# A change to a kernel

A Trainium2 kernel in raw Bass. Each change is traced through the code before it is run; then its result is given, and at the end why.

## The inputs

From the reference program:

~~~python
kernel_name = 'mk_flamingo_gated_d1_seqx_r4_f0c29f'
~~~

The reference program's inputs, by name, type and shape:

~~~text
x: float32 [64, 128, 512]
ctx_2048: float32 [64, 128, 512]
g_xattn: float32 [1]
g_ffn: float32 [1]
L0_xattn_Wh: float32 [4, 128, 128]
L0_xattn_wg_w: float32 [512, 512]
L0_xattn_wo_w: float32 [512, 512]
L0_xattn_gn_gamma: float32 [512]
L0_xattn_gn_beta: float32 [512]
L0_ffn_gate_w: float32 [1408, 512]
L0_ffn_up_w: float32 [1408, 512]
L0_ffn_down_w: float32 [512, 1408]
L0_ffn_gate_s: float32 [1408]
L0_ffn_up_s: float32 [1408]
L0_ffn_down_s: float32 [512]
~~~

## The kernel

This version passes the check below. Parts that the changes do not touch are left out, as marked.

~~~python
import numpy as np
import concourse.bass as bass
from concourse import mybir
from contextlib import ExitStack
B, S, D, H, HD, NI = 64, 128, 512, 4, 128, 11
INTER = NI * 128
NG = B // 4
LATE = B - 6
NS = 8
NP = (NG - NS) // 2
UP = 256.0
SEMAPHORES = (
    ["xt0", "xt1", "xt2", "whr", "whr2", "wgr0", "wgr1", "wgr2", "wgr3", "cols", "rows", "dec", "wor", "dld", "outb", "lowld", "vld"]
# ... lines 14 to 20 stand in the diff
    + ["sand", "opt", "opl", "oplp", "hsl", "u2", "c12", "c21", "c22", "ha", "hb"]
    + ["G", "tbx", "tbw", "tb2", "z", "v", "w", "lows", "o", "wo", "gm", "um", "dn"]
    + ["tbxh", "tbwh", "tb2h", "scaledhi", "whhi", "cthf", "zhi", "vev", "wev", "vhi", "wohi", "tg", "si", "hhi"]
    + ["st", "mv", "xn", "tbxe", "tbwe", "tb2e", "scaledlo", "whlo", "ctlf", "zlo", "acc", "and", "xlo", "lowm"]
    + ["ad", "ahi", "alo", "flag", "vlo", "wolo", "nm", "nr", "aff", "wm", "wylo", "wyb", "x2b", "x1", "st2", "mv2", "nm2", "xn2", "ds", "h", "hlo"]
    + ["mass", "bound", "lim"]
    + ["oe", "of", "gs", "top", "topd", "all", "inv", "dpk", "dmv"])
class Program:
    def __init__(self, engine, s):
        self.engine, self.s, self.seen = engine, s, {}
    def wait_ge(self, name, value):
        if self.seen.get(name, 0) < value:
            self.seen[name] = value
            self.engine.wait_ge(self.s[name], value)
# ... lines 35 to 39 left out
def ctl(g, h):
    return 4 * g + h - 1
def first_step(q):
# ... lines 43 to 51 stand in the diff
    return len(PARTS) * m + n + 1
def slot_free(p, n):
    g, j = divmod(n, 15)
# ... lines 55 to 58 left out
def gated_layer(nc, x, x_t, ctx_t, wh, wh_t, wg, wo, gate_t, up_t, down_t, cols, rows, decay, eye, out):
    f32, f32r, u32, i32 = mybir.dt.float32, mybir.dt.float32r, mybir.dt.uint32, mybir.dt.int32
    f16, bf16, u16 = mybir.dt.float16, mybir.dt.bfloat16, mybir.dt.uint16
# ... lines 62 to 65 left out
    with stack:
# ... lines 67 to 72 left out
        def lower(ap):
            return ap.bitcast(f16)[:, 0::2]
# ... lines 75 to 78 left out
        def over(name, base, kib, shape, dt=f32):
            return nc.alloc_sbuf_tensor_at(name, shape, dt, offset=at[base] + int(1024 * kib))
        gate = placed("gate", [128, 4, INTER])
        up = placed("up", [128, 4, INTER])
        xreg = placed("xreg", [128, NI * 512], f32r)
        wgs = [over(f"wgs{i}", "xreg", 8 * i, [128, 4, 512], f16) for i in range(2)]
        gs_ = [over(f"gs{i}", "xreg", 16 + 2 * i, [128, 4, 128], f16) for i in range(2)]
# ... lines 86 to 88 left out
        tbuf = misc[:, 0:1024].rearrange("p (t n) -> p t n", t=2)
        for i in range(2):
            placed(f"wyt{i}", [128, 4, 256])
        wyt = [over(f"wy_part{i}", f"wyt{i}", 0, [128, 4, 256], f16) for i in range(2)]
        turned = [placed(f"turned{i}", [128, 4, 256]) for i in range(2)]
        wh_first = [turned[0][:, 2 * i:2 * i + 2, :].rearrange("p k (h n) -> p (k h) n", h=2) for i in range(2)]
        down = over("down", "xreg", 0, [128, NI, 512])
# ... lines 96 to 98 left out
        reg = placed("reg", [128, 84 * 256], f32r)
        def part(kib, n, **dims):
            v = reg[:, 256 * kib:256 * kib + n * int(np.prod(list(dims.values())))]
            names = list(dims)
            return v.rearrange(f"p ({' '.join(names)} n) -> p {' '.join(names)} n", **dims)
        xnt = [[over(f"xnt{b}{i}", "reg", 16 * b + 8 * i, [128, 4, 512], f16) for i in range(2)] for b in range(2)]
# ... lines 105 to 107 left out
        def wh_and_z(q, h, b):
            at = 8192 + 512 * q + 128 * h
            apart = 1024 + 1536 * q + 384 * h + 128 * b
# ... lines 111 to 117 stand in the diff
        wos = [[over(f"wos{i}{k}", "reg", 4 + 8 * i + k, [128, 512], f16)[:, :] for k in range(4)] for i in range(2)]
        vs_first = [part(36 + 4 * i, 512, b=2) for i in range(2)]
        wyt_first = [over(f"wyt_first{i}", "reg", 32 + 2 * i, [128, 4, 128], f16) for i in range(2)]
# ... lines 121 to 154 left out
        sums = [over(f"sums{i}", "wyt0", 12 * i, [128, 6, 4, 128]) for i in range(2)]
        lowacc = over("lowacc", "nbuf", 0, [128, 768], u32)
        tops = over("tops", "nbuf", 0, [128, 128, 6])
        units = [("gate", 4 * i) for i in range(11)] + [("reg", 68 + 4 * i) for i in range(3)]
        oper = [[over(f"op{i}{part}", *units[2 * i + part], [128, 2, 512], f16) for part in range(2)] for i in range(7)]
        fa = over("fa", "reg", 44, [128, 2, 4, 256])
        fb = over("fb", "reg", 60, [128, 2, 4, 256])
        hall = over("hall", "reg", 0, [128, NI, 1024])
        hsp = [[over(f"hsp{b}{part}", "wyt0", 11 * b + 5.5 * part, [128, NI, 128], f16) for part in range(2)] for b in range(2)]
        down_later = [over(f"down_later{i}", *place, [128, 2, 512], bf16)
                      for i, place in enumerate((("gate", 6), ("gate", 14), ("gate", 22), ("gate", 30), ("gate", 38), ("reg", 78)))]
        wbuf = [over(f"wbuf{i}", *place, [128, 2, 7, 128]) for i, place in enumerate((("reg", 52), ("raw", 0), ("xr", 0)))]
        p1b = [over(f"p1b{i}", "xn", 2 * i, [128, 512]) for i in range(2)]
        p5b = [over(f"p5b{i}", "misc", 2 * i, [128, 512]) for i in range(2)]
        u2b = over("u2b", "reg", 80, [128, 512])
        c12b = over("c12b", "reg", 82, [128, 512])
# ... lines 171 to 173 left out
        po = stack.enter_context(nc.psum_tensor("po", [128, 2, 2, 256], f32))
        ptb = stack.enter_context(nc.psum_tensor("ptb", [128, 4, 128], f32))
        pyb = stack.enter_context(nc.psum_tensor("pyb", [128, 512], f32))
# ... lines 177 to 183 stand in the diff
        x1_s = nc.dram_tensor("x1_scratch", [128, B, D], f32, kind="Internal").ap()
        x_v = x
# ... lines 186 to 189 left out
        chunks = [(src[128 * k:128 * k + 128, :], dst[:, k, :])
                  for first in range(2) for src, dst in ((gate_t, gate), (up_t, up)) for k in (first, first + 2)]
        G1, G2, U2, S1, S2, S3, S4 = range(7)
# ... lines 193 to 230 left out
        def wyt_of(t):
            if t in (1, 3):
                return wyt_first
            return [w[:, :, 128 * (t % 2):128 * (t % 2) + 128] for w in wyt]
        def wt_of(q):
            return xbuf[:, :, :].rearrange("p t (k n) -> p (t k) n", n=256) if q == 1 else raw[:, 2:4, :].rearrange("p t (k n) -> p (t k) n", n=256)
        def tile_of(pair, t):
# ... lines 238 to 243 stand in the diff
        block = stack.enter_context(nc.Block())
        @block.sync
        def _(e):
# ... lines 247 to 286 left out
            def w_load(q):
                if q == 0:
                    p.wait_ge("ctlo", ctl(NG - 1, 3))
                elif q == 1:
                    p.wait_ge("sst", 64)
                    p.wait_ge("sand", 16)
# ... lines 293 to 299 stand in the diff
            def down_load(i):
                if i == 0:
# ... lines 302 to 305 left out
                e.dma_start(down[:, 3 * i:min(3 * i + 3, NI), :], down_t[rows, :].rearrange("(i p) n -> p i n", p=128)).then_inc(s["dld"], 16)
# ... lines 307 to 324 left out
            def out_store(q):
                p.wait_ge("of", 2 * q + 2)
# ... lines 327 to 335 stand in the diff
            def sums_store(u):
                k, half = divmod(u, 2)
                j0, j1 = ((0, 6), (6, 11))[half]
                p.wait_ge("sadd", 4 * u + 4)
                e.dma_start(ws_s[j0:j1, :, k, S1:S4 + 1, :].rearrange("j p o n -> p j (o n)"),
                            sums[u % 2][:, 0:j1 - j0, :, :].rearrange("p j o n -> p j (o n)")).then_inc(s["sst"], 16)
            def weights_copy(o, k):
                src, first = {G1: (gate, 0), G2: (gate, 2), U2: (up, 2)}[o]
# ... lines 344 to 362 stand in the diff
                if n == 1:
                    p.wait_ge("wylo", B // 2 - 2)
                    p.wait_ge("vlo", B // 2)
                if n == 2:
                    p.wait_ge("x1s0", 16 * (B // 4))
# ... lines 368 to 373 stand in the diff
                if q < 2 * NS + 4:
                    p.wait_ge("wo", B)
# ... lines 376 to 378 left out
                blocks_in(x2_s[q], to[:, q % 2, :, :], "x2l")
            def blocks_in(scratch, dst, name):
                src = scratch.rearrange("t (u r) (c a j) -> a r c (t u) j", u=4, c=4, a=4)
                for a in range(4):
                    to = dst[32 * a:32 * a + 32, :, :].rearrange("r c (x j) -> r c x j", j=32)
# ... lines 384 to 396 stand in the diff
            e.dma_start(xr[:, 2, :], x_v[:, 2, :]).then_inc(s["xt1"], 16)
            e.dma_start(xr[:, 3, :], x_v[:, 3, :]).then_inc(s["xl1"], 16)
# ... lines 399 to 421 left out
            for g in range(1, NG):
# ... lines 423 to 433 left out
                if not more:
                    p.wait_ge("xlo", xsplit(B // 2 - 1, 1))
                    w_load(0)
                    v_load(1)
                    w_load(1)
# ... lines 439 to 475 left out
            for g in range(NS):
                for step in range(15):
                    if step == 0 and g:
                        out_store(2 * g - 1)
# ... lines 480 to 490 stand in the diff
                        if piece == 12:
                            x2_out(q)
                            x1_store(q)
                        if piece == 3:
                            y_out(q)
# ... lines 496 to 512 stand in the diff
                            for q in range(4):
                                pair_in(2 * NS + q)
# ... lines 515 to 519 left out
            for m in range(NP):
                q = 2 * NS + 4 * m
                for j in range(NI):
# ... lines 523 to 528 left out
                    if n and j and n + 2 < NI * NP:
                        weights_in(n + 2)
                    if j == NI - 1 and m + 1 < NP:
                        weights_in(n + 3)
                    if j in (2, 4, 6, 8) and m + 1 < NP:
# ... lines 534 to 539 left out
            p.wait_ge("of", B - 1)
            e.dma_start(out_v[:, B - 2, :], xr[:, 6, :]).then_inc(s["outb"], 16)
            p.wait_ge("of", B)
# ... lines 543 to 547 left out
        def _(e):
            p = Program(e, s)
            def xt_hi(t):
                p.wait_ge("tbx", t + 1)
                e.copy(xt_to(t, 0), bank_x(t)).then_inc(s["tbxh"])
            def x_hi(u, half):
# ... lines 554 to 556 left out
                e.copy(unit_to(u, 0, half), unit(u, half)).then_inc(s["tbxh"])
            def ct_hi(g, h):
# ... lines 559 to 561 left out
                e.copy(ct[g % 2][0][:, h, :], raw[:, h, :]).then_inc(s["cthf"])
            def z_hi(n):
                p.wait_ge("z", n + 1)
                e.copy(zt[:, 0, n % 4, :], pz[n % 2]).then_inc(s["zhi"])
            def ct_first(h):
                p.wait_ge(f"ct{h // 2}", 16)
                e.copy(ct[0][0][:, h, :], raw[:, h, :]).then_inc(s["cthf"])
# ... lines 569 to 578 left out
            def v_out(t):
# ... lines 580 to 584 left out
                e.copy(tmp[:, 2 + t % 2, :].rearrange("p (h n) -> p h n", h=4), ps[t % 2][:, :, 0, :]).then_inc(s["vev"])
# ... lines 586 to 598 left out
            def v_hi(q):
# ... lines 600 to 606 left out
                e.copy(vs_of(q)[0], raw[:, 0:2, :]).then_inc(s["vhi"])
# ... lines 608 to 623 left out
            def affine(dst, src):
                for k in range(4):
                    last = e.activation(dst[:, k, :], src[:, k, :], ACT.Identity, bias=gb[:, 1, k:k + 1], scale=gb[:, 0, k:k + 1])
                last.then_inc(s["aff"])
            def y_affine(t):
                p.wait_ge("inv", 5)
                p.wait_ge("tbw", t + 1)
                if t >= 2:
                    p.wait_ge("wm", t - 1)
# ... lines 633 to 639 stand in the diff
                    p.wait_ge("v", B)
                elif t:
                    p.wait_ge("wo", t - 1)
                e.copy(wyt_of(t)[0][:, :, :], tile_of(wt_of(t // 2), t)).then_inc(s["tbwh"])
# ... lines 644 to 652 left out
            def x2_hi(t):
                p.wait_ge("tb2", t + 1)
                e.copy(x2_to(t, 0), bank_y(t)).then_inc(s["tb2h"])
# ... lines 656 to 666 stand in the diff
                    p.wait_ge("w", B)
                e.copy(hid[0][m % 11], tmp[:, m % 3, :]).then_inc(s["hhi"])
            def operand_hi(m, k):
# ... lines 670 to 674 left out
                if k == 0:
                    p.wait_ge("x2l", 64 * (2 * NS + 4 * m + 2))
                if k >= 3:
                    p.wait_ge("opt", 4 * m + {T1: 1, T3: 2, T2: 3, T4: 4}[o])
                e.copy(split(o, 0), before_split(o)).then_inc(s["oph"])
            def p1_copy(n):
# ... lines 681 to 683 left out
                e.copy(p1b[n % 2][:, :], bank_p1[n % 2]).then_inc(s["p1c"])
            def p5_copy(n):
# ... lines 686 to 688 left out
                e.copy(p5b[n % 2][:, :], bank_p5[n % 2]).then_inc(s["p5c"])
# ... lines 690 to 701 left out
            def split_hi(m, part):
# ... lines 703 to 707 left out
                else:
                    p.wait_ge("wo", B)
                    p.wait_ge("wylo", B // 2 - 2)
                    p.wait_ge("tb2e", 2 + 2 * NS)
                    p.wait_ge("x2s", 16 * (B // 2 - 2))
                e.copy(hsp[t % 2][0][:, i0:i1, :], hall[:, i0:i1, 128 * i:128 * i + 128]).then_inc(s["hsh"])
            def down_pack(i):
# ... lines 715 to 718 left out
                e.copy(down_first[:, 3 * i:min(3 * i + 3, NI), :], down[:, 3 * i:min(3 * i + 3, NI), :].bitcast(bf16)[:, :, 1::2]).then_inc(s["dpk"])
# ... lines 720 to 750 left out
            e.copy(whs[:, 0, :, :], wh_first[1]).then_inc(s["whhi"])
# ... lines 752 to 905 left out
        def _(e):
# ... lines 907 to 917 left out
            def norm(t):
# ... lines 919 to 922 left out
                e.tensor_scalar(xn[:, t % 2, :], xr[:, t % 4, :], mv[:, t % 8, 0:1], rs[:, t % 8:t % 8 + 1],
                                ALU.subtract, ALU.mult).then_inc(s["xn"])
            def xt_lo(t):
                p.wait_ge("tbxh", t + 1)
                e.tensor_tensor(xt_to(t, 1), bank_x(t), xt_to(t, 0), ALU.subtract).then_inc(s["tbxe"])
# ... lines 928 to 937 left out
            def z_lo(n):
                p.wait_ge("zhi", n + 1)
                e.tensor_tensor(zt[:, 1, n % 4, :], pz[n % 2], f(zt[:, 0, n % 4, :]), ALU.subtract).then_inc(s["zlo"])
            def power_above(of, src, done):
                e.tensor_scalar(lim[:, of:of + 1].bitcast(u32), src, 0x7F800000, 0x00800000, ALU.bitwise_and, ALU.bitwise_or).then_inc(s["lim"])
                p.wait_ge("lim", done + 1)
                e.reciprocal(lim[:, of + 1:of + 2], lim[:, of:of + 1]).then_inc(s["lim"])
# ... lines 945 to 956 left out
            def wg_lo(k):
                p.wait_ge("scaledhi", k + 2)
                e.scalar_tensor_tensor(wgs[1][:, k, :], tmp[:, k, :], lim[:, 5:6], wgs[0][:, k, :], ALU.mult, ALU.subtract).then_inc(s["scaledlo"])
# ... lines 960 to 966 left out
            def scale_tops():
                p.wait_ge("cols", 16)
                scales = colsb[:, 0:2 * NI].rearrange("p (c i) -> p c i", c=2)
                affine = colsb[:, 2 * NI + 2:2 * NI + 10].rearrange("p (c k) -> p c k", c=2)
                e.scalar_tensor_tensor(mags[:, :, :], scales, -1.0, scales, ALU.mult, ALU.max).then_inc(s["all"])
# ... lines 972 to 974 left out
                e.scalar_tensor_tensor(gb[:, :, :], affine, -1.0, affine, ALU.mult, ALU.max).then_inc(s["all"])
# ... lines 976 to 978 left out
                e.scalar_tensor_tensor(gb[:, 0, :], gb[:, 0, :], D ** 0.5, gb[:, 1, :], ALU.mult, ALU.add).then_inc(s["all"])
                p.wait_ge("all", 22)
                e.tensor_tensor(gb[:, 0, :], gb[:, 0, :], wo_lim[:, 0, :], ALU.mult).then_inc(s["all"])
# ... lines 982 to 986 left out
            def scale_powers():
# ... lines 988 to 990 left out
                e.scalar_tensor_tensor(inv[:, 0:2], inv[:, 4:6], 4.0, inv[:, 6:8], ALU.mult, ALU.mult).then_inc(s["all"])
                e.tensor_scalar(inv[:, 10:11], inv[:, 8:9], inv[:, 9:10], lim[:, 4:5], ALU.mult, ALU.mult).then_inc(s["all"])
                p.wait_ge("all", 27)
                e.tensor_tensor(inv[:, 2:3], inv[:, 0:1], inv[:, 1:2], ALU.mult).then_inc(s["all"])
# ... lines 995 to 998 left out
                e.tensor_scalar(inv[:, 11:12], inv[:, 10:11], D * 2.0 ** -14, None, ALU.mult).then_inc(s["all"])
# ... lines 1000 to 1004 left out
                affine = colsb[:, 2 * NI + 2:2 * NI + 10].rearrange("p (c k) -> p c k", c=2)
                factors = wo_lim[:, 0:1, :].broadcast_to((128, 2, 4))
                e.scalar_tensor_tensor(gb[:, :, :], affine, inv[:, 13:14], factors, ALU.mult, ALU.mult).then_inc(s["inv"])
# ... lines 1008 to 1022 left out
            def low_sums(u, quarter):
                p.wait_ge("sadd", 4 * u + 4)
                n = (768, 640)[u % 2]
                low_bits(sums[u % 2][:, :, :, :].rearrange("p j o n -> p (j o n)")[:, n * quarter:n * quarter + n], "sand")
            def v_lo(q):
                p.wait_ge("vhi", q + 1)
                e.tensor_tensor(vs_of(q)[1], raw[:, 0:2, :], f(vs_of(q)[0]), ALU.subtract).then_inc(s["vlo"])
# ... lines 1030 to 1035 left out
            def wo_lo(k):
                p.wait_ge("wohi", 2 * k + 2)
                e.scalar_tensor_tensor(wos[1][k], wo_from(k), wo_lim[:, 1, k:k + 1], wos[0][k], ALU.mult, ALU.subtract).then_inc(s["wolo"])
# ... lines 1039 to 1045 left out
            def y_normal(t):
# ... lines 1047 to 1050 left out
                e.tensor_scalar(nbuf[:, t % 2, :].rearrange("p (a n) -> p a n", a=2), po[:, :, t % 2, :],
                                mv[:, t % 8, 0:1], rs[:, t % 8:t % 8 + 1], ALU.subtract, ALU.mult).then_inc(s["nr"])
            yb_read = [("vst1", 16 * (B // 2))]
            def y_blocks(t):
                p.wait_ge("nr", t + 1)
                if t >= 6:
                    p.wait_ge("wys", 16 * (t // 2 - 2))
                else:
                    p.wait_ge("alo", 1)
                e.transpose(tbuf[:, t % 2, :], nbuf[:, t % 2, :]).then_inc(s["wyb"])
            def wy_mul(t):
                p.wait_ge("aff", t + 1)
                p.wait_ge(f"wl{t // 2 % 2}", 16)
                wt = tile_of(wt_of(t // 2), t)
                e.tensor_tensor(wt, wt, tile_of(turned[0], t), ALU.mult).then_inc(s["wm"])
# ... lines 1066 to 1072 stand in the diff
                                ALU.subtract).then_inc(s["tbwe"])
            def x1(t):
                p.wait_ge("wo", t + 1)
                p.wait_ge(f"xa{t // 2 % 2}", 16 * (t // 4 + 1))
                p.wait_ge("inv", 6)
                e.scalar_tensor_tensor(xr[:, t % 4, :], py(t), tgx[:, 0:1], xr[:, t % 4, :], ALU.mult, ALU.add).then_inc(s["x1"])
# ... lines 1079 to 1083 left out
            def norm2(t):
# ... lines 1085 to 1089 left out
                e.tensor_scalar(xn[:, t % 2, :], xr[:, t % 4, :], mv2[:, t % 8, 0:1], rs2[:, t % 8:t % 8 + 1],
                                ALU.subtract, ALU.mult).then_inc(s["xn2"])
            def x2_lo(t):
                p.wait_ge("tb2h", t + 1)
                e.tensor_tensor(x2_to(t, 1), bank_y(t), x2_to(t, 0), ALU.subtract).then_inc(s["tb2e"])
            def x2_blocks(t):
                p.wait_ge("xn2", t + 1)
                if t >= 6:
                    p.wait_ge("x2s", 16 * (t // 2 - 2))
# ... lines 1099 to 1105 stand in the diff
                p.wait_ge("opl", 5 * m + 1)
                if k >= 2:
                    p.wait_ge("oplp", 2 * m + k - 1)
                p.wait_ge("opt", 4 * m + k)
                p.wait_ge("x2l", 64 * (2 * NS + 4 * m + 2))
                e.tensor_tensor(dst, x, y, ALU.subtract).then_inc(s["opt"])
            def operand_lo(m, k):
                o = (A1, B2, A2, T1, T2, T3, T4)[k]
                p.wait_ge("oph", 7 * m + k + 1)
                e.tensor_tensor(split(o, 1), before_split(o), split(o, 0), ALU.subtract).then_inc(s["oplp" if k in (1, 2) else "opl"])
# ... lines 1116 to 1132 left out
            def prepare(m, stage):
                if stage == 0:
                    operand_lo(m, 0)
                    combine(m, 0)
                if stage == 1:
# ... lines 1138 to 1140 left out
                if stage == 2:
# ... lines 1142 to 1144 left out
                if stage == 3:
# ... lines 1146 to 1176 left out
            def hidden_of(n, src, gates, half, name):
                j = n % NI
                p.wait_ge("dmv", 6)
                e.scalar_tensor_tensor(hall[:, j, 512 * half:512 * half + 512], src, colsb[:, NI + j:NI + j + 1], gates,
                                       ALU.mult, ALU.mult).then_inc(s[name])
# ... lines 1182 to 1192 left out
            def hidden(g, j):
# ... lines 1194 to 1197 left out
                e.scalar_tensor_tensor(tmp[:, m % 3, :], banks[2 * (n % 2) + 1], colsb[:, NI + j:NI + j + 1], tmp[:, m % 3, :],
                                       ALU.mult, ALU.mult).then_inc(s["h"])
            def finish(t):
# ... lines 1201 to 1203 left out
                e.tensor_tensor(yb, down_bank(t), ds[:, :], ALU.mult).then_inc(s["oe"])
# ... lines 1205 to 1207 left out
                e.tensor_tensor(xr[:, 4 + t % 4, :], xr[:, 4 + t % 4, :], yb, ALU.add).then_inc(s["of"])
# ... lines 1209 to 1224 left out
            e.scalar_tensor_tensor(gs_[1][:, :, :].rearrange("p h n -> p (h n)"), banks[0], lim[:, 1:2],
                                   gs_[0][:, :, :].rearrange("p h n -> p (h n)"), ALU.mult, ALU.subtract).then_inc(s["scaledlo"])
# ... lines 1227 to 1235 left out
            e.tensor_tensor(whs[:, 1, :, :], wh_first[1], f(whs[:, 0, :, :]),
                            ALU.subtract).then_inc(s["whlo"])
# ... lines 1238 to 1310 left out
            e.scalar_tensor_tensor(xr[:, 7, :].rearrange("p (h n) -> p h n", h=4), acc, lim[:, 0:1],
                                   xr[:, 3, :].rearrange("p (h n) -> p h n", h=4), ALU.mult, ALU.mult).then_inc(s["ad"])
            p.wait_ge("ad", 1)
            e.scalar_tensor_tensor(xr[:, 7, :], xr[:, 7, :], -1.0, xr[:, 7, :], ALU.mult, ALU.max).then_inc(s["ad"])
# ... lines 1315 to 1317 left out
            e.scalar_tensor_tensor(a_sb[1][:, :], xr[:, 7, :], 1.0, f(a_sb[0][:, :]), ALU.max,
                                   ALU.subtract).then_inc(s["alo"])
# ... lines 1320 to 1338 left out
            e.tensor_tensor(tgx[:, :], tg[:, 0:1], inv[:, 12:13], ALU.mult).then_inc(s["inv"])
# ... lines 1340 to 1366 left out
            e.tensor_scalar(ds[:, :], ds[:, :], tg[:, 1:2], inv[:, 3:4], ALU.mult, ALU.mult).then_inc(s["ds"])
            e.tensor_scalar(colsb[:, 0:NI], colsb[:, 0:NI], 1.0 / UP, None, ALU.mult).then_inc(s["gs"])
            p.wait_ge("inv", 2)
            e.tensor_scalar(colsb[:, NI:2 * NI], colsb[:, NI:2 * NI], inv[:, 2:3], 1.0 / UP, ALU.mult, ALU.mult).then_inc(s["gs"])
# ... lines 1371 to 1412 left out
            for m in range(NP):
# ... lines 1414 to 1431 left out
                for i in range(7):
                    finish(t + i)
                    if m + 1 < NP:
# ... lines 1435 to 1437 left out
        def _(e):
            p = Program(e, s)
            powers = [0]
            def power(dst, var, eps, name, scale=None):
                if scale is None:
                    e.tensor_scalar(dst, var, eps, None, ALU.add).then_inc(s["eps"])
                else:
                    e.tensor_scalar(dst, var, eps, scale, ALU.add, ALU.mult).then_inc(s["eps"])
# ... lines 1446 to 1448 left out
            def minus_mean(dst, mean, std, name):
                e.tensor_tensor(dst, mean, std, ALU.mult).then_inc(s["eps"])
                powers[0] += 1
                p.wait_ge("eps", powers[0])
                e.tensor_scalar(dst, dst, -1.0, None, ALU.mult).then_inc(s[name])
# ... lines 1454 to 1462 left out
            def x_lo(u, half):
                p.wait_ge("tbxh", 4 + xsplit(u, half))
                e.tensor_tensor(unit_to(u, 1, half), unit(u, half), unit_to(u, 0, half), ALU.subtract).then_inc(s["xlo"])
            def ct_lo(g, h):
# ... lines 1467 to 1469 left out
                e.tensor_tensor(ct[g % 2][1][:, h, :], raw[:, h, :], f(ct[g % 2][0][:, h, :]), ALU.subtract).then_inc(s["ctlo"])
# ... lines 1471 to 1488 left out
            def ct_split(g, h):
# ... lines 1490 to 1495 left out
                e.tensor_tensor(lo, raw[:, h, :], f(hi), ALU.subtract).then_inc(s["ctlo"])
            def ct_first(h):
                p.wait_ge("cthf", h + 1)
# ... lines 1499 to 1505 stand in the diff
                cols = (slice(0, 768), slice(768, INTER))[half]
                g1, g2, u1, u2 = [f(w[:, i, cols]).rearrange("p (j n) -> p j n", n=128)
                                  for w, i in ((gate, k), (gate, 2 + k), (up, k), (up, 2 + k))]
                to = [sums[u % 2][:, 0:(6, 5)[half], o, :] for o in range(4)]
                p.wait_ge("wld0", 32 * (k + 1))
                p.wait_ge("wld1", 32 * (k + 1))
                p.wait_ge("G", 1)
                p.wait_ge("whlo", 1)
                if u >= 2:
                    p.wait_ge("sst", 16 * (u - 1))
                    p.wait_ge("sand", 4 * (u - 1))
                p.wait_ge("sadd", n)
                x, y, op = ((u1, u2, ALU.add), (to[0], g1, ALU.subtract), (g1, u1, ALU.subtract), (g2, to[1], ALU.subtract))[o]
                e.tensor_tensor(to[o], x, y, op).then_inc(s["sadd"])
            def residue(part):
                e.tensor_tensor(lower(part), part, upper(part), ALU.subtract).then_inc(s["sres"])
            def weights_residue(c):
                p.wait_ge("sadd", 8 + 8 * (c // 4))
                p.wait_ge("and", 2 * c + 2)
                p.wait_ge("all", 2 * c + 2)
                residue(chunks[c][1])
# ... lines 1527 to 1535 stand in the diff
                e.tensor_tensor(p5b[n % 2][:, :], p5b[n % 2][:, :], p1b[n % 2][:, :], ALU.add).then_inc(s["p15"])
            def operand_lo(m, k):
                o = (A1, B2, A2)[k]
                p.wait_ge("oph", 7 * m + k + 1)
                e.tensor_tensor(split(o, 1), before_split(o), split(o, 0), ALU.subtract).then_inc(s["oplp"])
            def split_lo(m, part):
# ... lines 1542 to 1544 left out
                e.tensor_tensor(hsp[t % 2][1][:, i0:i1, :], hall[:, i0:i1, 128 * i:128 * i + 128],
                                hsp[t % 2][0][:, i0:i1, :], ALU.subtract).then_inc(s["hsl"])
            def hidden_lo(m):
                p.wait_ge("hhi", m + 1)
                e.tensor_tensor(hid[1][m % 11], tmp[:, m % 3, :], hid[0][m % 11], ALU.subtract).then_inc(s["hlo"])
# ... lines 1550 to 1613 left out
            def attention(n):
                for q, piece in pieces(n):
                    if piece == 0:
                        y_rstd_pair(q)
                    if piece == 7:
                        wy_pair_lo(q)
                    if piece == 9:
                        rstd2_pair(q)
            for g in range(NS):
                for step in range(15):
# ... lines 1624 to 1627 left out
                    if step == 11:
                        attention(15 * g + 10)
                    if step != 10:
# ... lines 1631 to 1645 stand in the diff
                split_lo(m, 5)
                for part in range(6, len(PARTS)):
                    split_lo(m, part)
        @block.tensor
        def _(e):
            p = Program(e, s)
            def three(dst, lhs, rhs, k, n, low=None):
                for i, (a, b) in enumerate(((0, 0), (0, 1), (1, 0))):
                    if i == 2 and low:
                        p.wait_ge(*low)
# ... lines 1656 to 1676 left out
            def z(n):
                g, h = divmod(n, 4)
# ... lines 1679 to 1693 left out
            def v(t, half):
                g, b = divmod(t, 4)
# ... lines 1696 to 1746 left out
            def x2_t(t):
# ... lines 1748 to 1750 left out
                else:
                    p.wait_ge("tb2e", t - 1)
# ... lines 1753 to 1762 left out
            def wo_pair(q):
                p.wait_ge("tbwh", q + 3)
                p.wait_ge(*{2: ("tb2e", 4)}.get(q, ("x1", 2 * q)))
# ... lines 1766 to 1769 left out
                p.wait_ge("wylo", q - 1)
# ... lines 1771 to 1779 left out
            def down_part(exact, dst, act, row, packed, start, stop):
                last = e.matmul(dst, act, packed, start=start, stop=stop and exact)
                if not exact:
                    last = e.matmul(dst, act, lower(down[:, row, :]), start=False, stop=stop)
# ... lines 1784 to 1789 left out
            def up_mm(exact, g, j):
                n = 15 * g + j
                if j == 0:
                    p.wait_ge("tb2e", 2 * g + 4)
                    if g == 0:
                        p.wait_ge("wld0", 64)
                        p.wait_ge("wld1", 64)
                        p.wait_ge("acc", B)
                        p.wait_ge("flag", 1)
                        if not exact:
                            p.wait_ge("sres", residues("gate"))
# ... lines 1801 to 1804 left out
                for which, i in ((0, 0), (0, 1), (1, 0), (1, 1)):
                    if n == 1 and which and i == 0:
                        o(3)
                    wt = (gate, up)[which]
                    for k in range(4):
                        last = with_part(exact, banks[2 * (n % 2) + which], wt[:, k, 128 * j:128 * j + 128],
# ... lines 1811 to 1813 left out
            def down_mm(exact, g, t):
# ... lines 1815 to 1818 left out
                if g == 0:
                    p.wait_ge("dld", 64)
                    p.wait_ge("dpk", 4)
                    if not exact:
                        p.wait_ge("sres", residues("down"))
                done = 0
                for first, end in ((0, NI - 1), (NI - 1, NI)) if t == 0 else ((0, NI),):
                    if end == NI:
                        p.wait_ge("hlo", 11 * g + 11)
                    for part in range(2):
                        for i in range(first, end):
                            last = down_part(exact, down_bank(4 * g + t), hid[part][i][:, sl], i, down_first[:, i, :],
# ... lines 1831 to 1833 left out
            def half_sums(exact, w, *sums):
                for dst, weight, o, k, total, name in reversed(sums):
                    for i in range(2):
                        for kt in range(2):
                            last = with_part(exact, dst, w[0 if name != "p4" else 1][:, kt, weight, :], [oper[o][q][:, kt, :] for q in range(2)], i,
# ... lines 1839 to 1844 left out
            def seven(exact, n):
                m, j = divmod(n, NI)
# ... lines 1847 to 1852 stand in the diff
                else:
                    p.wait_ge("h", NI * NS)
# ... lines 1855 to 1857 left out
                half_sums(exact, w, (p5, S1, T1, 0, 2, "p5"), (p1, G1, A1, 0, 2, "p1"))
                late = [fourth_of(n - 1)] if j else []
# ... lines 1860 to 1865 left out
                half_sums(exact, w, *late, (p6, S2, T2, 0, 2, "p6"))
# ... lines 1867 to 1870 left out
                half_sums(exact, w, (p5, S4, B2, 2, 4, "p3"), (p1, G2, A2, 2, 4, "p2"))
# ... lines 1872 to 1874 left out
                half_sums(exact, w, (p6, S3, T3, 2, 4, "p7"))
            def down_of(exact, t):
# ... lines 1877 to 1880 left out
                m, tile = divmod(t - 4 * NS, 8)
                if t == 4 * NS:
                    p.wait_ge("dmv", 6)
                    if not exact:
                        p.wait_ge("sres", residues("down"))
                done = 0
                for runs in ((((0, 5),), ((5, 9),), ((9, NI),)) if tile < 2 else (((0, 5), (5, NI)),)):
                    if tile == 0 and runs[0][0] == 5:
                        n = NI * m + NI - 1
                        half_sums(exact, (None, wbuf[n % 3]), fourth_of(n))
                    for part in range(2):
                        for first, end in runs:
                            for i in range(first, end):
                                p.wait_ge(("hsh", "hsl")[part], parts_with(m, tile, i))
                                last = down_part(exact, down_bank(t), hsp[t % 2][part][:, i, :], i, down_later[i // 2][:, i % 2, :],
# ... lines 1896 to 1898 left out
            def ffn(exact):
                first_groups(exact)
                for m in range(NP):
                    for j in range(NI):
                        seven(exact, NI * m + j)
                    for t in range(4 * NS + 8 * m, 4 * NS + 8 * m + 8):
                        down_of(exact, t)
            def first_groups(exact):
                for g in range(NS):
                    for step in range(15):
                        for q, piece in pieces(15 * g + step):
                            if piece == 0 and q > 3:
                                o(q)
                            if piece == 9:
                                wo_pair(q)
                        if step < 11:
                            up_mm(exact, g, step)
                        else:
                            down_mm(exact, g, step - 11)
# ... lines 1918 to 2089 left out
~~~

## The check

Each version is built for the chip and then run in the instruction-level simulator with its race detector on. The run must end, and the outputs must be finite and agree with the reference within bounds. A version can fail by a data race, a semaphore race, a deadlock, NaN or inf, wrong values, a read of memory that it has not written, or a refusal by the build. The simulator fills memory that was never written with NaN and refuses most reads of bytes that still belong to an earlier tile.

## Change 1, to the kernel above

~~~diff
--- before.py
+++ after.py
@@ -14,7 +14,7 @@
     + [f"xl{i}" for i in range(4)]
     + [f"{name}{i}" for name in ("ct", "vst", "wst", "wl", "xa", "x1s", "res", "out") for i in range(2)]
     + ["wys", "wyl", "x2s", "x2l"]
-    + ["sld", "sres", "wld0", "wld1"]
+    + ["sres", "wld0", "wld1"]
     + ["ones", "eps", "rs", "rs2", "cthi", "ctlo", "sadd", "p15"]
     + ["wq0", "wq1", "wq2", "sst", "gst"]
     + ["p1", "p2", "p3", "p4", "p5", "p6", "p7", "p1c", "p5c", "sa", "sb", "oph", "hsh"]
@@ -43,9 +43,8 @@
     return 7 * (q - 3) // 2 + 1 if q > 3 else 2 * q - 6
 def pieces(n):
     return [(q, n - first_step(q)) for q in range(2, B // 2) if 0 <= n - first_step(q) <= 12]
-STAGED = 18
 def residues(of, j=0):
-    return {"gate": 8, "down": 14, "stage": 15 + j}[of]
+    return {"gate": 8, "down": 14, "sums": 15 + j}[of]
 PARTS = [(0, 0, 5), (1, 0, 5), (0, 5, 9), (1, 5, 9), (0, 9, NI), (1, 9, NI)] + [(i, *part) for i in range(2, 8) for part in ((0, 5), (5, NI))]
 def parts_with(m, i, unit):
     n = [k for k, (tile, first, end) in enumerate(PARTS) if tile == i and first <= unit < end][0]
@@ -111,7 +110,7 @@
             return reg[:, at:at + 2 * apart].rearrange("p (a n) -> p a n", a=2)[:, :, 0:128]
         hid = [[over(f"hid{i}{m}", "reg", (m if m < 4 else m + 4 if m < 8 else m + 8, 20 + m)[i], [128, 512], f16)[:, :] for m in range(NI)]
                for i in range(2)]
-        stage = [over(f"stage{i}", "reg", 72 + 8 * i, [128, 2, 4, 128]) for i in range(2)]
+        turned_odd = [over(f"turned_odd{i}", "reg", 72 + 8 * i, [128, 4, 256]) for i in range(2)]
         down_first = over("down_first", "reg", 33, [128, NI, 512], bf16)
         vs_later = [part(52 + 4 * i, 512, b=2) for i in range(2)]
         x2t = [over(f"x2t{i}", "reg", 68 + 8 * i, [128, 4, 512], f16) for i in range(2)]
@@ -177,7 +176,7 @@
         pz = [po[:, i, :, :].rearrange("p a n -> p (a n)") for i in range(2)]
         v_s = nc.dram_tensor("v_scratch", [128, B, D], f32, kind="Internal").ap()
         w_s = nc.dram_tensor("w_scratch", [NG, 128, 4, 512], f32, kind="Internal").ap()
-        wy_s = nc.dram_tensor("wy_scratch", [2, 128, D], f32, kind="Internal").ap()
+        wy_s = nc.dram_tensor("wy_scratch", [2, 2, 128, D], f32, kind="Internal").ap()
         x2_s = nc.dram_tensor("x2_scratch", [B // 2, 2, 128, D], f32, kind="Internal").ap()
         ws_s = nc.dram_tensor("ws_scratch", [NI, 128, 2, 7, 128], f32, kind="Internal").ap()
         top_s = nc.dram_tensor("top_scratch", [128, 6], f32, kind="Internal").ap()
@@ -238,6 +237,10 @@
             return pair[:, :, 128 * (t % 2):128 * (t % 2) + 128]
         def wo_from(k):
             return up[:, 1 + 2 * (k // 2), 512 * (k % 2):512 * (k % 2) + 512]
+        def turned_y(q):
+            return turned[0] if q % 2 == 0 else turned_odd[0]
+        def turned_x2(q):
+            return turned[1] if q % 2 == 0 else turned_odd[1]
         def x2_pair(q, i):
             return x2t[i][:, :, 256 * (q % 2):256 * (q % 2) + 256]
         s = {name: stack.enter_context(nc.semaphore(f"s_{name}")) for name in SEMAPHORES}
@@ -293,7 +296,7 @@
                 elif q == 2:
                     p.wait_ge("tbwe", 2)
                 else:
-                    p.wait_ge("wylo", q - 2)
+                    p.wait_ge("wm", q + 2)
                 p.wait_ge("wst0", 32 * (q // 2 + 1))
                 p.wait_ge("wst1", 32 * (q // 2 + 1))
                 e.dma_start(wt_of(q), w_s[q // 2, :, :, 256 * (q % 2):256 * (q % 2) + 256]).then_inc(s[f"wl{q % 2}"], 16)
@@ -327,9 +330,9 @@
                 e.dma_start(out_v[:, 2 * q:2 * q + 2, :], xr[:, 4 + 2 * (q % 2):6 + 2 * (q % 2), :]).then_inc(s[f"out{q % 2}"], 16)
             def y_out(q):
                 p.wait_ge("wyb", 2 * q - 2)
-                if q > 2:
-                    p.wait_ge("wyl", 64 * (q - 2))
-                e.dma_start(wy_s.rearrange("t p n -> p t n"), tbuf).then_inc(s["wys"], 16)
+                if q > 3:
+                    p.wait_ge("wyl", 64 * (q - 3))
+                e.dma_start(wy_s[q % 2].rearrange("t p n -> p t n"), tbuf).then_inc(s["wys"], 16)
             def x2_out(q):
                 p.wait_ge("x2b", 2 * q - 2)
                 e.dma_start(x2_s[q].rearrange("t p n -> p t n"), xbuf[:, :, :]).then_inc(s["x2s"], 16)
@@ -344,19 +347,9 @@
                 p.wait_ge("sres", residues("gate"))
                 e.dma_start(ws_s[:, :, k, o, :].rearrange("j p n -> p j n"),
                             src[:, first + k, :].rearrange("p (j n) -> p j n", n=128)).then_inc(s["gst"], 16)
-            def stage_load(j):
-                if j == 0:
-                    p.wait_ge("sst", 64)
-                    p.wait_ge("w", B)
-                if j >= 2:
-                    p.wait_ge("sst", 64 + 16 * (j - 1))
-                e.dma_start(stage[j % 2][:, :, :, :], ws_s[j, :, :, S1:S4 + 1, :]).then_inc(s["sld"], 16)
-            def stage_store(j):
-                p.wait_ge("sres", residues("stage", j))
-                e.dma_start(ws_s[j, :, :, S1:S4 + 1, :], stage[j % 2][:, :, :, :]).then_inc(s["sst"], 16)
             def weights_in(n):
                 if n < 3:
-                    p.wait_ge("sst", 64 + 16 * NI)
+                    p.wait_ge("sst", 64)
                     p.wait_ge("gst", 96)
                 if n == 0:
                     p.wait_ge("o", B // 2)
@@ -368,6 +361,7 @@
                     p.wait_ge("x1s1", 16 * (B // 4))
                 if n >= 3:
                     p.wait_ge("p4", n - 2)
+                    p.wait_ge("sres", residues("sums", n - 3))
                 e.dma_start(wbuf[n % 3][:, :, :, :], ws_s[n % NI]).then_inc(s[f"wq{n % 3}"], 16)
             def pair_in(q):
                 p.wait_ge("x2s", 16 * (q - 1))
@@ -384,13 +378,13 @@
                     e.dma_start(to, src[a]).then_inc(s[name], 16)
             def y_in(q):
                 p.wait_ge("wys", 16 * (q - 1))
-                p.wait_ge(*(("wm", q + 2) if q > 2 else ("wm", 4)))
-                blocks_in(wy_s, turned[0], "wyl")
+                p.wait_ge(*(("wylo", q - 3) if q > 3 else ("wm", 4)))
+                blocks_in(wy_s[q % 2], turned_y(q), "wyl")
             def x2_in(q):
                 p.wait_ge("x2s", 16 * (q - 1))
-                if q > 2:
-                    p.wait_ge("tb2e", q + 2)
-                blocks_in(x2_s[q], turned[1], "x2l")
+                if q > 3:
+                    p.wait_ge("tb2e", q + 1)
+                blocks_in(x2_s[q], turned_x2(q), "x2l")
             e.dma_start(xr[:, 0, :], x_v[:, 0, :]).then_inc(s["xt0"], 16)
             e.dma_start(xr[:, 1, :], x_v[:, 1, :]).then_inc(s["xl0"], 16)
             e.dma_start(ident[:, :], eye).then_inc(s["xt2"], 16)
@@ -480,11 +474,6 @@
                     if step == 4:
                         residual(2 * g)
                         residual(2 * g + 1)
-                    j, late = divmod(15 * g + step - STAGED, 8)
-                    if 0 <= j < NI and late == 0:
-                        stage_load(j)
-                    if 0 <= j < NI and late == 3:
-                        stage_store(j)
                     if 1 <= g <= 6 and step == 14:
                         weights_copy((G1, G2, U2)[(g - 1) // 2], (g - 1) % 2)
                     for q, piece in pieces(15 * g + step):
@@ -496,17 +485,16 @@
                         if piece == 2 and 2 < q < B // 2 - 2:
                             v_load(q + 2)
                         if piece == 4:
+                            w_load(q)
                             y_in(q)
-                        if piece == 5:
-                            w_load(q)
                         if piece == 7:
                             x_again(q)
                     if g == 0 and step == 1:
                         x1_store(0)
                         x1_store(1)
-                    if g + 1 < NS and step == (9 if g else 10):
+                    if g + 1 < NS and step == (5 if g else 10):
                         x2_in(2 * g + 2)
-                    if g + 1 < NS and step == (12 if g else 13):
+                    if g + 1 < NS and step == (9 if g else 13):
                         x2_in(2 * g + 3)
                     if g == NS - 1:
                         if step == 5:
@@ -633,7 +621,7 @@
                 affine(tile_of(turned[0], t), bank_y(t))
             def y_pair_affine(q):
                 p.wait_ge("wyl", 64 * (q - 1))
-                affine(turned[0], turned[0])
+                affine(turned_y(q), turned_y(q))
             def wy_hi(t):
                 p.wait_ge("wm", t + 1)
                 if t == 1:
@@ -656,11 +644,11 @@
             def wy_pair_hi(q):
                 p.wait_ge("wm", q + 3)
                 p.wait_ge("wo", 2 * q if q > 2 else 3)
-                e.copy(wyt[0][:, :, :], wt_of(q)).then_inc(s["tbwh"])
+                e.copy(wyt[0][:, :, :], turned_y(q)[:, :, :]).then_inc(s["tbwh"])
             def x2_pair_hi(q):
                 p.wait_ge("x2l", 64 * (q - 1))
                 p.wait_ge("um", 11 * (q // 2))
-                e.copy(x2_pair(q, 0), turned[1][:, :, :]).then_inc(s["tb2h"])
+                e.copy(x2_pair(q, 0), turned_x2(q)[:, :, :]).then_inc(s["tb2h"])
             def hidden_hi(m):
                 p.wait_ge("h", m + 1)
                 if m == 0:
@@ -1066,7 +1054,7 @@
             def wy_pair_mul(q):
                 p.wait_ge("aff", q + 3)
                 p.wait_ge(f"wl{q % 2}", 16 * (q // 2 + 1))
-                e.tensor_tensor(wt_of(q), wt_of(q), turned[0][:, :, :], ALU.mult).then_inc(s["wm"])
+                e.tensor_tensor(turned_y(q)[:, :, :], wt_of(q), turned_y(q)[:, :, :], ALU.mult).then_inc(s["wm"])
             def wy_lo(t):
                 p.wait_ge("tbwh", t + 1)
                 e.tensor_tensor(wyt_of(t)[1][:, :, :], tile_of(wt_of(t // 2), t), wyt_of(t)[0][:, :, :],
@@ -1099,7 +1087,7 @@
                 e.transpose(xbuf[:, t % 2, :], xn[:, t % 2, :]).then_inc(s["x2b"])
             def x2_pair_lo(q):
                 p.wait_ge("tb2h", q + 3)
-                e.tensor_tensor(x2_pair(q, 1), turned[1][:, :, :], x2_pair(q, 0), ALU.subtract).then_inc(s["tb2e"])
+                e.tensor_tensor(x2_pair(q, 1), turned_x2(q)[:, :, :], x2_pair(q, 0), ALU.subtract).then_inc(s["tb2e"])
             def combine(m, k):
                 a1, a2, b1, b2 = fa[:, :, 0:2, :], fa[:, :, 2:4, :], fb[:, :, 0:2, :], fb[:, :, 2:4, :]
                 dst, x, y = ((a1, b1, a1), (b1, b2, b1), (b2, b2, a1), (a2, a2, b2))[k]
@@ -1499,7 +1487,7 @@
                 e.tensor_tensor(ct[0][1][:, h, :], raw[:, h, :], f(ct[0][0][:, h, :]), ALU.subtract).then_inc(s["ctlf"])
             def wy_pair_lo(q):
                 p.wait_ge("tbwh", q + 3)
-                e.tensor_tensor(wyt[1][:, :, :], wt_of(q), wyt[0][:, :, :], ALU.subtract).then_inc(s["wylo"])
+                e.tensor_tensor(wyt[1][:, :, :], turned_y(q)[:, :, :], wyt[0][:, :, :], ALU.subtract).then_inc(s["wylo"])
             def weight_sums(n):
                 u, o = divmod(n, 4)
                 k, half = divmod(u, 2)
@@ -1527,9 +1515,12 @@
             def down_residue(i):
                 p.wait_ge("dld", 64)
                 residue(down[:, 2 * i:min(2 * i + 2, NI), :].rearrange("p i n -> p (i n)"))
-            def stage_residue(j):
-                p.wait_ge("sld", 16 * (j + 1))
-                residue(stage[j % 2][:, :, :, :].rearrange("p k o n -> p (k o n)"))
+            def sums_residue(n):
+                p.wait_ge(f"wq{n % 3}", 16 * (n // 3 + 1))
+                whole = wbuf[n % 3][:, :, :, :].rearrange("p k o n -> p k (o n)")
+                low, high = [wbuf[n % 3][:, :, :, :].rearrange("p k o n -> p (k o n)").bitcast(dt).rearrange("p (k m) -> p k m", k=2)
+                             [:, :, 256 * S1 + first::2] for dt, first in ((f16, 0), (bf16, 1))]
+                e.tensor_tensor(low, whole[:, :, 128 * S1:], high, ALU.subtract).then_inc(s["sres"])
             def p15(n):
                 p.wait_ge("p1c", n + 1)
                 p.wait_ge("p5c", n + 1)
@@ -1631,15 +1622,15 @@
                         attention(15 * g + step)
                     if g == 0 and step in (2, 4, 6, 7):
                         down_residue((2, 4, 6, None, 7).index(step))
-                    j, late = divmod(15 * g + step - STAGED, 8)
-                    if 0 <= j < NI and late == 2:
-                        stage_residue(j)
                     if g == NS - 1 and step == 11:
                         operand_lo(0, 1)
                         operand_lo(0, 2)
+            sums_residue(0)
             for m in range(NP):
                 for j in range(NI):
                     p15(NI * m + j)
+                    if NI * m + j + 1 < NI * NP:
+                        sums_residue(NI * m + j + 1)
                     if j in (6, 7, 9, 10):
                         split_lo(m, (6, 7, 9, 10).index(j))
                 split_lo(m, 4)
@@ -1847,6 +1838,8 @@
                 w = (wbuf[n % 3], wbuf[(n - 1) % 3])
                 p1, p5, p6 = bank_p1[n % 2], bank_p5[n % 2], bank_p6[n % 2]
                 p.wait_ge(f"wq{n % 3}", 16 * (n // 3 + 1))
+                if not exact:
+                    p.wait_ge("sres", residues("sums", n))
                 if n >= 2:
                     p.wait_ge("sa", n - 1)
                     p.wait_ge("c12", n - 1)
~~~

### Trace

1. The diff, hunk by hunk.
- SEMAPHORES: `sld` goes.
- `STAGED` goes; `residues` key "stage" becomes "sums".
- `stage` at reg 72 and 80 KiB becomes `turned_odd`, same bytes (4 KiB each).
- `wy_s` gains a leading axis of 2; `turned_y`, `turned_x2` choose by parity.
- `w_load(q)`, q > 2: waits `wm` q+2 instead of `wylo` q-2.
- `y_out`: `wyl` 64*(q-3) for q > 3, writes `wy_s[q % 2]`.
- `stage_load`, `stage_store` go; `weights_in` waits `sst` 64, plus `sres` for n >= 3.
- `y_in`: `wylo` q-3 for q > 3. `x2_in`: `tb2e` q+1 for q > 3.
- Sync loop: `w_load` moves to piece 4 before `y_in`; `x2_in` moves to steps 5 and 9 (g > 0).
- Affine, mul, hi and lo use `turned_y`; the x2 split uses `turned_x2`.
- `sums_residue(n)` on gpsimd over `wbuf[n % 3]`; tensor waits `sres` when not exact.

2. `sums_residue`: are slices and counts right? A `wbuf` half k holds 7*128 = 896 words. S1 is 3, so `whole[:, :, 384:]` has 512 words. As 2-byte elements a half is 1792; `256*3 + first::2` gives 512. Shapes agree, all SBUF, legal for gpsimd. `sres` is 14 after the gate and down residues, so n = 0 gives 15 and n gives 15+n, as `residues` says. `weights_in(3)` waits `p4` 1 and `sres` 15: the slot's reader and modifier are both done.

3. Could that residue deadlock? `sums_residue(n+1)` follows `p15(n)`, which needs `p1c` and `p5c` of n. `seven(n+1)` needs sres 16+n. No dependence of `p15(n)` on n+1 appears. `sums_residue(0)` needs `wq0` 16 from `weights_in(0)`, which now needs `sst` 64, the four sum stores. The gate parts G1, G2, U2 are copied after `sres` 8, so they already carry residues. Nothing loops back.

4. Who lived in reg 72..76 and 80..84 before `turned_odd`? The printed overlays: `x2t` covers 68..72 and 76..80; `hid` ends at 31; `vs_later` is 52..60. The removed `stage_load(0)` waited `w` B. `y_in(3)` follows `y_out(3)`, which waits `wyb` 4, so `o(3)` has run; `o(3)` stands inside `up_mm` at n == 1. The Trainium skill states that matmuls complete in program order, so matmuls queued earlier are finished. Lines 105-107 and 121-154 are left out; no conflict is visible.

5. Later owners: `oper[6][0]` at reg 72, `u2b` at 80, `c12b` at 82. `operand_hi` k = 0 waits `x2l` 64*18, hence `pair_in(19)`, hence `wo` 64, and `wo_pair(31)` waits `wylo` 30, the last reader of `turned_odd[0]`. For the first of these the chain is complete; the writers of `u2b` and `c12b` are left out.

6. The y path counts. Pair q raises `wm` to q+3 and `wylo` to q-1. `w_load(3)` waits wm 5, pair 2's mul, the last reader of `raw[:, 2:4]`, since hi and lo now read `turned_y`. `y_in(4)` waits wylo 1, pair 2's lo, the last reader of `turned[0]`. `y_in(31)` waits wylo 28, pair 29. These match the parity.

7. Can two `y_in` be in flight on `wyl`? `y_in(q)` no longer waits wm q+2 itself, but `w_load(q)` stands immediately before it on the same queue and does: wm q+2 needs pair q-1's affine, which waited `wyl` 64*(q-2). So `y_in(q-1)` has landed. `y_out(q)` needs wyl 64*(q-3), `y_in(q-2)`, the last reader of `wy_s[q % 2]`; that value was already proven by `w_load(q-1)`. No ambiguity on `wyl`.

8. Same question for `x2l`. `blocks_in` issues four DMAs, each `.then_inc(s[name], 16)`. `x2_in(2)` goes to `turned[1]` at g 0 step 10, `x2_in(3)` to `turned_odd[1]` at step 13. The old code held pair 3 back by `tb2e` 5, which is `x2_pair_lo(2)`, after `x2_pair_hi(2)` had waited `x2l` 64. Now `if q > 3` skips it: `x2_in(3)` waits only `x2s` 32.

9. Does the queue between steps 10 and 13 prove that `x2_in(2)` landed? n = 11: `y_out(5)` waits wyb 8 and wyl 128; `x_again(4)`. n = 12: `x2_out(3)` waits `x2b` 4; `x1_store(3)`; `w_load(5)` waits wm 7, pair 4's mul; `y_in(5)` waits wys 64 and wylo 2. None names `x2l` or `tb2e`. Could vector order help through wm 7? `x2_pair_hi(2)` waits `um` 11, the end of group 0's up products, so `x2_pair_lo(2)` belongs after about step 10, while pair 4 (first step 4) reaches its mul around step 11. The vector loop is left out, so its exact place is not seen.

10. A later pair avoids reliance on that. g = 1: `x2_in(4)` at step 5 (n = 20), `x2_in(5)` at step 9 (n = 24). `x2_in(5)` waits `x2s` 64 and `tb2e` 6, which is pair 3's lo. `x2_pair_hi(4)` waits `x2l` 192 and `um` 22, which only the end of group 1's up products gives (n = 25). `x2_in(5)` is issued at n = 24. The waits there on wyl, wm and wyb concern y pairs. Nothing printed makes `x2_in(4)` finish before `x2_in(5)` starts, as far as waits on `x2l` and `tb2e` go.

11. Consequence, if nothing else orders the two groups: `x2l` stands at 128 and eight DMAs can be in flight. In that case the wait 192 for pair 4 can be met by some increments of pair 5's blocks. The Trainium skill warns of exactly this: two in-flight DMAs sharing a semaphore can fill one another's count, and completion is not FIFO per issuing engine. The data hazard behind it would be `x2_pair_hi(4)` reading `turned[1]` too early. The middle trip g = 3 (pairs 8, 9; tb2e 10) and last trip g = 6 (pairs 14, 15; tb2e 16) would repeat it.

12. Does `pair_in` show that such sharing is harmless? Four pairs are issued together there, but `operand_hi` waits for the total 64*18, which needs every increment. The x2 split waits for a partial count, so that case differs.

13. `x2s` for the earlier `x2_in(4)`: `x2_out(5)` at n = 20 precedes it, yet `x2_blocks(10)` waits x2s 48 before that store, so 48 is unambiguous. This one holds.

14. Weighing: counts, shapes, `wyl` and residues close. The split of x2 into two buffers leaves one counter with two groups, and the sync queue does not wait on `x2l` between them. The forecast is a semaphore race on `x2l`, at `x2_pair_hi(2)` or soon after, with the early read of `turned[1]` as its data side.

Verdict before the run: it fails with a semaphore race (chance of passing: 12 in 100).

### Result

The version passed the check. It also gave the right result on a Trainium2 chip.

## Why change 1 passed

A near version failed with a data race:

~~~text
RaceCondition: Single-core race (core 0)
WRITE(stage0_82) without proper synchronization with prior op READ(turned_odd0_84) which is Pool instruction #295, but this WRITE is only synchronized with Pool instructions through #294. The current op is SDMA packets on HWDGE queue of SP (qSPDynamicHW) engines 0,1,2,3,4,5,6,7,8,9,10,11,12,13,14,15 (#210 on engine 0).
Prior Instruction I-8799 :  PL TensorTensor wait:S[s_tbwh]>=8 out=[dt.float16@wy_part1_54_set:[[1024, 128], [1, 1024]]] in=[dt.float32@turned_odd0_84_set:[[1024, 128], [1, 1024]], dt.float16@wy_part0_53_set:[[1024, 128], [1, 1024]]] op=AluOpType.subtract  update:S[s_wylo]++1
[cut]
~~~

From that version to this one (the hunks that bear on the fault; 5 others are left out):

~~~diff
--- before.py
+++ after.py
@@ -112,5 +111,4 @@
         hid = [[over(f"hid{i}{m}", "reg", (m if m < 4 else m + 4 if m < 8 else m + 8, 20 + m)[i], [128, 512], f16)[:, :] for m in range(NI)]
                for i in range(2)]
-        stage = [over(f"stage{i}", "reg", 72 + 8 * i, [128, 2, 4, 128]) for i in range(2)]
         turned_odd = [over(f"turned_odd{i}", "reg", 72 + 8 * i, [128, 4, 256]) for i in range(2)]
         down_first = over("down_first", "reg", 33, [128, NI, 512], bf16)
@@ -350,17 +348,7 @@
                 e.dma_start(ws_s[:, :, k, o, :].rearrange("j p n -> p j n"),
                             src[:, first + k, :].rearrange("p (j n) -> p j n", n=128)).then_inc(s["gst"], 16)
-            def stage_load(j):
-                if j == 0:
-                    p.wait_ge("sst", 64)
-                    p.wait_ge("w", B)
-                if j >= 2:
-                    p.wait_ge("sst", 64 + 16 * (j - 1))
-                e.dma_start(stage[j % 2][:, :, :, :], ws_s[j, :, :, S1:S4 + 1, :]).then_inc(s["sld"], 16)
-            def stage_store(j):
-                p.wait_ge("sres", residues("stage", j))
-                e.dma_start(ws_s[j, :, :, S1:S4 + 1, :], stage[j % 2][:, :, :, :]).then_inc(s["sst"], 16)
             def weights_in(n):
                 if n < 3:
-                    p.wait_ge("sst", 64 + 16 * NI)
+                    p.wait_ge("sst", 64)
                     p.wait_ge("gst", 96)
                 if n == 0:
@@ -374,4 +362,5 @@
                 if n >= 3:
                     p.wait_ge("p4", n - 2)
+                    p.wait_ge("sres", residues("sums", n - 3))
                 e.dma_start(wbuf[n % 3][:, :, :, :], ws_s[n % NI]).then_inc(s[f"wq{n % 3}"], 16)
             def pair_in(q):
@@ -486,9 +475,4 @@
                         residual(2 * g)
                         residual(2 * g + 1)
-                    j, late = divmod(15 * g + step - STAGED, 8)
-                    if 0 <= j < NI and late == 0:
-                        stage_load(j)
-                    if 0 <= j < NI and late == 3:
-                        stage_store(j)
                     if 1 <= g <= 6 and step == 14:
                         weights_copy((G1, G2, U2)[(g - 1) // 2], (g - 1) % 2)
@@ -1532,7 +1516,10 @@
                 p.wait_ge("dld", 64)
                 residue(down[:, 2 * i:min(2 * i + 2, NI), :].rearrange("p i n -> p (i n)"))
-            def stage_residue(j):
-                p.wait_ge("sld", 16 * (j + 1))
-                residue(stage[j % 2][:, :, :, :].rearrange("p k o n -> p (k o n)"))
+            def sums_residue(n):
+                p.wait_ge(f"wq{n % 3}", 16 * (n // 3 + 1))
+                whole = wbuf[n % 3][:, :, :, :].rearrange("p k o n -> p k (o n)")
+                low, high = [wbuf[n % 3][:, :, :, :].rearrange("p k o n -> p (k o n)").bitcast(dt).rearrange("p (k m) -> p k m", k=2)
+                             [:, :, 256 * S1 + first::2] for dt, first in ((f16, 0), (bf16, 1))]
+                e.tensor_tensor(low, whole[:, :, 128 * S1:], high, ALU.subtract).then_inc(s["sres"])
             def p15(n):
                 p.wait_ge("p1c", n + 1)
@@ -1636,13 +1623,13 @@
                     if g == 0 and step in (2, 4, 6, 7):
                         down_residue((2, 4, 6, None, 7).index(step))
-                    j, late = divmod(15 * g + step - STAGED, 8)
-                    if 0 <= j < NI and late == 2:
-                        stage_residue(j)
                     if g == NS - 1 and step == 11:
                         operand_lo(0, 1)
                         operand_lo(0, 2)
+            sums_residue(0)
             for m in range(NP):
                 for j in range(NI):
                     p15(NI * m + j)
+                    if NI * m + j + 1 < NI * NP:
+                        sums_residue(NI * m + j + 1)
                     if j in (6, 7, 9, 10):
                         split_lo(m, (6, 7, 9, 10).index(j))
@@ -1852,4 +1839,6 @@
                 p1, p5, p6 = bank_p1[n % 2], bank_p5[n % 2], bank_p6[n % 2]
                 p.wait_ge(f"wq{n % 3}", 16 * (n // 3 + 1))
+                if not exact:
+                    p.wait_ge("sres", residues("sums", n))
                 if n >= 2:
                     p.wait_ge("sa", n - 1)
~~~

`turned_odd[0]` occupies reg 72 to 76 KiB, the bytes `stage[0]` also had in the near version. The message shows the clash: the write of `stage0_82` was ordered with Pool only through #294, while #295 still read `turned_odd0_84`. That read waits `s_tbwh` >= 8, so it is `wy_pair_lo(5)` (q+3 = 8); the write is `stage_load(0)`, issued at n = 18, whose printed waits are `sst` 64 and `w` B, neither naming `wylo`. `y_in(7)` at n = 19 waits `wylo` 4, which pair 5's read raises, so a later stage load would have been ordered behind that read. This version drops both stage transfers, so that writer is gone.

The residue now runs in place in `wbuf[n % 3]`. It could break in three places, each with a line. `sums_residue` waits `wq{n % 3}` before touching a load. The non-exact `seven` waits `residues("sums", n)` before reading. `weights_in` for n >= 3 waits `p4` n-2 and `residues("sums", n - 3)`, so no reload overtakes Pool, even where `exact` skips the tensor wait. The code sets these orders.

For `x2l`, the run shows only that the checker accepts it. Its exact reason is not shown.

The trace in hindsight. Step 14 and the verdict went wrong: "Nothing printed makes `x2_in(4)` finish before `x2_in(5)` starts" was turned into a forecast that the checker would report a semaphore race. In steps 10 to 12 the counts are right, and the Trainium skill does warn of two in-flight DMAs on one semaphore. What went unchecked is whether other waits order the two groups: `y_in(8)` waits `wys` 112, which `y_out(8)` raises, and the SP queue issued `y_out(8)` after `x2_in(4)` and before `x2_in(5)`. The passing kernel held a hint: `weight_sums` for u = 2 waits `sst` 16, while `sums_store(1)` waits only `sadd` 8, so on the printed lines two stores may share `sst` there too. Step 12 compared only with the total count in `operand_hi`. The message lists that queue's engines with a number on engine 0, which suggests tracking per engine; this is likely, not shown. On the chip one right run does not refute the skill's warning; nothing shows that the run met skewed engines.

Steps 2 and 3 closed the residue's real risks correctly. Steps 1 and 4 noted the shared bytes and the removed `stage_load(0)`, but not that removing `stage` is what frees them.

To carry over. When a buffer takes over bytes of a staging area, check that every staging transfer is gone, has finished before the new writer, or waits for the new reader, and that an in-place replacement is waited for by the next load and by each consumer that reads the changed bytes. Before forecasting a semaphore race between DMAs of one issuing queue, look for the same partial wait in the passing kernel.
